# Rebalancing Vector and GpSimd work in a raw Bass two-layer conditioned block, and splitting the last output tile into pieces

A Trainium2 kernel in raw Bass, reviewed for correctness before it was run.

## The reference

~~~python
import numpy as np
import jax
import jax.numpy as jnp
def _softmax(x, axis=-1):
    return jax.nn.softmax(x, axis=axis)
def _gelu(x):
    return jax.nn.gelu(x, approximate=True)
def _silu(x):
    return jax.nn.silu(x)
def _sigmoid(x):
    return jax.nn.sigmoid(x)
def _layernorm(x, axis=-1, eps=1e-05):
    m = jnp.mean(x, axis=axis, keepdims=True)
    v = jnp.var(x, axis=axis, keepdims=True)
    return (x - m) / jnp.sqrt(v + eps)
def _scatter_add(tgt, idx, src, axis=0):
    return tgt.at[idx].add(src)
def _segment_sum(src, seg, n):
    return jax.ops.segment_sum(src, seg, n)
kernel_name = 'mk_cond_seq_d1_seqx_r4_0da689'
def setup_inputs(seed: int=0):
    np.random.seed(seed)
    _w = jnp.asarray
    def _rec_inputs():
        import jax
        import jax.numpy as jnp
        _rk = jax.random.key(seed)
        x = -0.000125 + 0.9999 * jax.random.normal(jax.random.fold_in(_rk, 1), (16, 256, 256), jnp.float32)
        _lenS = 256 - jax.random.randint(jax.random.fold_in(_rk, 7), (16,), 0, max(1, 256 // 4) + 1, jnp.int32)
        _lenS2 = 256 - jax.random.randint(jax.random.fold_in(_rk, 8), (16,), 0, max(1, 256 // 4) + 1, jnp.int32)
        condB_t = jax.random.uniform(jax.random.fold_in(_rk, 11), (16,), jnp.float32, 0.0, 0.983423)
        return (x, condB_t)
    x, condB_t = _rec_inputs()
    def _L0_cond_setup():
        import jax, jax.numpy as jnp
        import numpy as np
        import math
        B, S, D, E = (32, 256, 256, 128)
        def _layer_norm(x, gamma, beta, eps=1e-05):
            mean = jnp.mean(x, axis=(-2, -1), keepdims=True)
            var = jnp.mean(jnp.square(x - mean), axis=(-2, -1), keepdims=True)
            return (x - mean) * jax.lax.rsqrt(var + eps) * gamma + beta
        def _noise_encoding(t, channels):
            half = channels // 2
            freqs = jnp.exp(jnp.arange(half, dtype=jnp.float32) * (-math.log(10000.0) / (half - 1)))
            emb = 5000.0 * t[:, None] * freqs[None, :]
            return jnp.concatenate([jnp.sin(emb), jnp.cos(emb)], axis=1)
        key = jax.random.key(seed)
        ks = jax.random.split(key, 20)
        def lin(k, fan_in, shape):
            return jax.random.normal(k, shape, jnp.float32) / np.sqrt(fan_in)
        inp = {'x': jax.random.normal(ks[0], (B, S, D), jnp.float32), 't': jax.random.uniform(ks[1], (B,), jnp.float32), 'W1': lin(ks[2], E, (E, 4 * E)), 'b1': jnp.zeros((4 * E,), jnp.float32), 'W2': lin(ks[3], 4 * E, (4 * E, 4 * E)), 'b2': jnp.zeros((4 * E,), jnp.float32), 'Wsc': lin(ks[4], 4 * E, (4 * E, D)), 'bsc': jnp.zeros((D,), jnp.float32), 'Wsh': lin(ks[5], 4 * E, (4 * E, D)), 'bsh': jnp.zeros((D,), jnp.float32), 'gamma': jnp.ones((S, D), jnp.float32), 'beta': jnp.zeros((S, D), jnp.float32), 'W_in': lin(ks[6], D, (D, D)), 'b_in': jnp.zeros((D,), jnp.float32), 'W_out': lin(ks[7], D, (D, D)), 'b_out': jnp.zeros((D,), jnp.float32)}
        return inp
    _L0_cond_all = _L0_cond_setup()
    _L0_cond_in = {k: v for k, v in _L0_cond_all.items() if k in ('W1', 'b1', 'W2', 'b2', 'Wsc', 'bsc', 'Wsh', 'bsh', 'gamma', 'beta', 'W_in', 'b_in', 'W_out', 'b_out')}
    del _L0_cond_all
    return {'x': x, 'condB_t': condB_t, 'L0_cond_W1': _L0_cond_in['W1'], 'L0_cond_b1': _L0_cond_in['b1'], 'L0_cond_W2': _L0_cond_in['W2'], 'L0_cond_b2': _L0_cond_in['b2'], 'L0_cond_Wsc': _L0_cond_in['Wsc'], 'L0_cond_bsc': _L0_cond_in['bsc'], 'L0_cond_Wsh': _L0_cond_in['Wsh'], 'L0_cond_bsh': _L0_cond_in['bsh'], 'L0_cond_gamma': _L0_cond_in['gamma'], 'L0_cond_beta': _L0_cond_in['beta'], 'L0_cond_W_in': _L0_cond_in['W_in'], 'L0_cond_b_in': _L0_cond_in['b_in'], 'L0_cond_W_out': _L0_cond_in['W_out'], 'L0_cond_b_out': _L0_cond_in['b_out']}
def reference(x, condB_t, L0_cond_W1, L0_cond_b1, L0_cond_W2, L0_cond_b2, L0_cond_Wsc, L0_cond_bsc, L0_cond_Wsh, L0_cond_bsh, L0_cond_gamma, L0_cond_beta, L0_cond_W_in, L0_cond_b_in, L0_cond_W_out, L0_cond_b_out):
    import jax
    import jax.numpy as jnp
    def _L0_cond_ref(x, t, W1, b1, W2, b2, Wsc, bsc, Wsh, bsh, gamma, beta, W_in, b_in, W_out, b_out):
        import jax, jax.numpy as jnp
        import numpy as np
        import math
        B, S, D, E = (32, 256, 256, 128)
        def _layer_norm(x, gamma, beta, eps=1e-05):
            mean = jnp.mean(x, axis=(-2, -1), keepdims=True)
            var = jnp.mean(jnp.square(x - mean), axis=(-2, -1), keepdims=True)
            return (x - mean) * jax.lax.rsqrt(var + eps) * gamma + beta
        def _noise_encoding(t, channels):
            half = channels // 2
            freqs = jnp.exp(jnp.arange(half, dtype=jnp.float32) * (-math.log(10000.0) / (half - 1)))
            emb = 5000.0 * t[:, None] * freqs[None, :]
            return jnp.concatenate([jnp.sin(emb), jnp.cos(emb)], axis=1)
        h = _noise_encoding(t, E)
        h = jax.nn.silu(h @ W1 + b1)
        h = h @ W2 + b2
        scale = (h @ Wsc + bsc)[:, None, :]
        shift = (h @ Wsh + bsh)[:, None, :]
        out = jax.nn.silu(scale * _layer_norm(x, gamma, beta) + shift)
        out = out @ W_in + b_in
        out = jax.nn.silu(scale * _layer_norm(out, gamma, beta) + shift)
        out = out @ W_out + b_out
        return out + x
    x = _L0_cond_ref(x, condB_t, L0_cond_W1, L0_cond_b1, L0_cond_W2, L0_cond_b2, L0_cond_Wsc, L0_cond_bsc, L0_cond_Wsh, L0_cond_bsh, L0_cond_gamma, L0_cond_beta, L0_cond_W_in, L0_cond_b_in, L0_cond_W_out, L0_cond_b_out)
    return x
_drawn_inputs = setup_inputs
def setup_inputs(seed=0):
    import zlib
    import numpy as np
    out = dict(_drawn_inputs(seed))
    spreads = {'L0_cond_b1': (0.0, 0.1),
     'L0_cond_b2': (0.0, 0.1),
     'L0_cond_bsc': (0.0, 0.1),
     'L0_cond_bsh': (0.0, 0.1),
     'L0_cond_gamma': (1.0, 0.2),
     'L0_cond_beta': (0.0, 0.281),
     'L0_cond_b_in': (0.0, 0.1),
     'L0_cond_b_out': (0.0, 0.1)}
    factors = {}
    for name, (base, spread) in spreads.items():
        noise = np.random.default_rng([zlib.crc32(name.encode()), seed]).standard_normal(out[name].shape)
        drawn = base * np.exp(spread * noise) if base else spread * noise
        out[name] = jnp.asarray(drawn.astype(out[name].dtype))
    for name, factor in factors.items():
        out[name] = (out[name] * factor).astype(out[name].dtype)
    return out
~~~

## The kernel before

This version passed the check below.

~~~python
from contextlib import ExitStack
import math
import numpy as np
import concourse.bass as bass
from concourse import mybir
F32 = mybir.dt.float32
BF16 = mybir.dt.bfloat16
ALU = mybir.AluOpType
ACT = mybir.ActivationFunctionType
AX = mybir.AxisListType
P = 128
B, S, D = 16, 256, 256
E = 128
H = 4 * E
C = D // P
KH = H // P
BP = 2
NP = B // BP
EPS = 1e-5
assert C == 2
GROUPS = ((0, 1), (1, 2), (2, 3), (3, 5), (5, 7), (7, NP))
CHAIN_OF_STEP = {0: 2, 1: 3, 3: 4, 5: 5}
N_WARM = 12
POOL_ONLY = (4,)
PRODUCTS = ["Y0", "Y1"] + [f"{layer}{p + 2 if layer == 'Y' else p}" for p in range(NP - 2) for layer in "YO"] + [f"O{NP - 2}", f"O{NP - 1}"]
ACCUMULATORS = 3
WARM_AFTER = 4
WARM_BETWEEN = 2
TURN_1 = 6.25
TURN_2 = 17.0 / 512.0
TURN_3 = 2.0 * math.pi - TURN_1 - TURN_2
ROUND = 1.5 * 2.0 ** 23
PI_BELOW = 3.1415925
COL_B1, COL_B2, COL_BSC, COL_BSH, COL_BIN, COL_BOUT = 0, KH, 2 * KH, 2 * KH + C, 2 * KH + 2 * C, 2 * KH + 3 * C
N_BIAS = 2 * KH + 4 * C
COL_FREQ, COL_TURNS, COL_PHASE = 0, 1, 2
def build(nc, x, t, w1, w2, wsc, wsh, biases, gamma, beta, w_in, w_out, enc, out):
    with ExitStack() as ctx:
        def sb(name, shape, dt=F32):
            return ctx.enter_context(nc.sbuf_tensor(name, shape, dt))
        def sem(name):
            return ctx.enter_context(nc.semaphore(name))
        x_sb = sb("x_sb", [P, NP, C, BP, S])
        act1 = sb("act1", [P, NP, C, BP, S])
        act2 = sb("act2", [P, NP, C, BP, S])
        o_sb = sb("o_sb", [P, NP, C, BP, S])
        squares = sb("squares", [P, S], BF16)
        w1_sb = sb("w1_sb", [P, H])
        w2_sb = sb("w2_sb", [P, KH, H])
        wss_sb = sb("wss_sb", [P, KH, 2, D])
        win_sb = sb("win_sb", [P, C, D])
        wout_sb = sb("wout_sb", [P, C, D])
        gamma_sb = sb("gamma_sb", [P, C, S])
        beta_sb = sb("beta_sb", [P, C, S])
        bias_sb = sb("bias_sb", [P, N_BIAS])
        enc_sb = sb("enc_sb", [P, 3])
        t_sb = sb("t_sb", [P, B])
        mean_w = sb("mean_w", [P, P])
        wsum = sb("wsum", [P, C])
        wmean = sb("wmean", [P, C])
        minus_half = sb("minus_half", [P, B])
        zeros = sb("zeros", [P, 512], BF16)
        angle = sb("angle", [P, B])
        turns = sb("turns", [P, B])
        h0 = sb("h0", [P, B])
        h1 = sb("h1", [P, KH, B])
        h2 = sb("h2", [P, KH, B])
        cond = sb("cond", [P, 2, C, B])
        mean_b = sb("mean_b", [P, 1])
        b_in_c = sb("b_in_c", [P, C])
        bn = sb("bn", [P, B, 6])
        part = sb("part", [P, B, 2])
        dev = sb("dev", [P, B])
        dev2 = sb("dev2", [P, B])
        neg_m1 = sb("neg_m1", [P, B])
        var1 = sb("var1", [P, B])
        rstd1 = sb("rstd1", [P, B])
        rowsum = sb("rowsum", [P, NP, C, BP])
        shift2 = sb("shift2", [P, NP, C, BP])
        wrow = sb("wrow", [P, NP, C, BP])
        wrow_sum = sb("wrow_sum", [P, NP, BP])
        sumsq = sb("sumsq", [P, NP, C, BP])
        sumsq_sum = sb("sumsq_sum", [P, NP, BP])
        var2 = sb("var2", [P, NP, BP])
        rstd2 = sb("rstd2", [P, NP, BP])
        big = [ctx.enter_context(nc.psum_tensor(f"big{i}", [P, C, BP * S], F32)) for i in range(ACCUMULATORS)]
        stat1 = ctx.enter_context(nc.psum_tensor("stat1", [P, 512], F32))
        stat2 = ctx.enter_context(nc.psum_tensor("stat2", [P, 512], F32))
        t_in, enc_in, w1_in, bias_in, w2_in = sem("t_in"), sem("enc_in"), sem("w1_in"), sem("bias_in"), sem("w2_in")
        wsc_in, wsh_in, win_in, wout_in = sem("wsc_in"), sem("wsh_in"), sem("win_in"), sem("wout_in")
        gamma_in, beta_in = sem("gamma_in"), sem("beta_in")
        x_in = [sem(f"x_in{p}") for p in range(NP)]
        out_done = sem("out_done")
        enc_step = sem("enc_step")
        zeros_set, consts_set = sem("zeros_set"), sem("consts_set")
        h0_ready, h1_mm, h1_ready = sem("h0_ready"), sem("h1_mm"), sem("h1_ready")
        h2_mm, h2_ready, cond_mm, cond_ready = sem("h2_mm"), sem("h2_ready"), sem("cond_mm"), sem("cond_ready")
        wsum_ready, wmean_ready = sem("wsum_ready"), sem("wmean_ready")
        mean_b_mm, mean_b_ready, b_in_c_ready = sem("mean_b_mm"), sem("mean_b_ready"), sem("b_in_c_ready")
        bn_done, part_ready = sem("bn_done"), sem("part_ready")
        mean1_mm, dev_ready, dev2_ready = sem("mean1_mm"), sem("dev_ready"), sem("dev2_ready")
        negm1_ready, var1_mm, var1_ready = sem("negm1_ready"), sem("var1_mm"), sem("var1_ready")
        rstd1_ready, centred, scaled, z1_ready = sem("rstd1_ready"), sem("centred"), sem("scaled"), sem("z1_ready")
        scaled_first, z1_first_ready = sem("scaled_first"), sem("z1_first_ready")
        act1_ready, mean2_mm, y_mm = sem("act1_ready"), sem("mean2_mm"), sem("y_mm")
        wrow_ready, wrow_sum_ready, sumsq_sum_ready = sem("wrow_ready"), sem("wrow_sum_ready"), sem("sumsq_sum_ready")
        shift2_ready, squared, var2_mm, var2_ready = sem("shift2_ready"), sem("squared"), sem("var2_mm"), sem("var2_ready")
        rstd2_ready, weighted, z2_ready, act2_ready = sem("rstd2_ready"), sem("weighted"), sem("z2_ready"), sem("act2_ready")
        o_mm, o_ready = sem("o_mm"), sem("o_ready")
        def bias_col(col, k=0):
            return bias_sb[:, col + k:col + k + 1]
        def pool_batches(p):
            return range(BP) if p in POOL_ONLY else range(1, BP)
        def pool_count(p):
            return sum(len(pool_batches(q)) for q in range(p))
        def dve_count(p):
            return BP * p - pool_count(p)
        def y_slot(p):
            return big[PRODUCTS.index(f"Y{p}") % ACCUMULATORS]
        def o_slot(p):
            return big[PRODUCTS.index(f"O{p}") % ACCUMULATORS]
        def wait_accumulator(pe, name):
            n = PRODUCTS.index(name)
            if n >= ACCUMULATORS:
                last = PRODUCTS[n - ACCUMULATORS]
                q = int(last[1:])
                if last[0] == "Y":
                    pe.wait_ge(weighted, C * BP * (q + 1))
                else:
                    pe.wait_ge(o_ready, C * (q + 1))
        block = ctx.enter_context(nc.Block())
        @block.sync
        def _(sp):
            def load_x(p):
                sp.dma_start(x_sb[:, p], x[p]).then_inc(x_in[p], 16)
            sp.dma_start(t_sb[:], t.rearrange("(a b) -> a b", a=1).to_broadcast([P, B])).then_inc(t_in, 16)
            sp.dma_start(enc_sb[:], enc).then_inc(enc_in, 16)
            sp.dma_start(bias_sb[:], biases).then_inc(bias_in, 16)
            sp.dma_start(w1_sb[:], w1).then_inc(w1_in, 16)
            sp.dma_start(w2_sb[:], w2.rearrange("(k p) n -> p k n", p=P)).then_inc(w2_in, 16)
            load_x(0)
            sp.dma_start(wss_sb[:, :, 0, :], wsc.rearrange("(k p) n -> p k n", p=P)).then_inc(wsc_in, 16)
            sp.dma_start(wss_sb[:, :, 1, :], wsh.rearrange("(k p) n -> p k n", p=P)).then_inc(wsh_in, 16)
            load_x(1)
            sp.dma_start(gamma_sb[:], gamma).then_inc(gamma_in, 16)
            sp.dma_start(beta_sb[:], beta).then_inc(beta_in, 16)
            sp.dma_start(win_sb[:], w_in.rearrange("(k p) n -> p k n", p=P)).then_inc(win_in, 16)
            load_x(2)
            load_x(3)
            sp.dma_start(wout_sb[:], w_out.rearrange("(k p) n -> p k n", p=P)).then_inc(wout_in, 16)
            for p in range(4, NP):
                load_x(p)
            for p in range(NP):
                for c in range(C):
                    sp.wait_ge(o_ready, C * p + c + 1)
                    sp.dma_start(out[p, :, c], o_sb[:, p, c]).then_inc(out_done, 16)
            sp.wait_ge(out_done, 16 * C * NP)
        @block.gpsimd
        def _(pool):
            nc.gpsimd.memset(minus_half[:], -0.5)
            nc.gpsimd.memset(mean_w[:], 1.0 / P).then_inc(consts_set, 1)
            pool.wait_ge(consts_set, 1)
            def layer1_rstd(g):
                lo, hi = BP * GROUPS[g][0], BP * GROUPS[g][1]
                pool.wait_ge(var1_ready, g + 1)
                nc.gpsimd.tensor_tensor(rstd1[:, lo:hi], var1[:, lo:hi], minus_half[:, lo:hi], ALU.pow).then_inc(rstd1_ready, 1)
            def layer1_input(p):
                if p == 0:
                    pool.wait_ge(gamma_in, 16)
                    pool.wait_ge(beta_in, 16)
                for n, b in enumerate(pool_batches(p)):
                    pool.wait_ge(centred, pool_count(p) + n + 1)
                    nc.gpsimd.tensor_tensor(act1[:, p, :, b], act1[:, p, :, b], gamma_sb[:], ALU.mult).then_inc(scaled, 1)
                for n, b in enumerate(pool_batches(p)):
                    pool.wait_ge(scaled, pool_count(p) + n + 1)
                    nc.gpsimd.tensor_tensor(act1[:, p, :, b], act1[:, p, :, b], beta_sb[:], ALU.add).then_inc(z1_ready, 1)
            def layer2_rstd(p):
                pool.wait_ge(var2_ready, p + 1)
                nc.gpsimd.tensor_tensor(rstd2[:, p], var2[:, p], minus_half[:, 0:BP], ALU.pow).then_inc(rstd2_ready, 1)
            for p in range(3):
                layer1_rstd(p)
                layer1_input(p)
            layer1_rstd(3)
            for p in range(NP):
                if CHAIN_OF_STEP.get(p + 1, 0) > 3:
                    layer1_rstd(CHAIN_OF_STEP[p + 1])
                layer2_rstd(p)
                if p + 3 < NP:
                    layer1_input(p + 3)
        @block.scalar
        def _(act):
            nc.scalar.preload_act_table_set("silu_and_others")
            act.wait_ge(enc_step, 8)
            nc.scalar.activation(h0[:], angle[:], ACT.Sin).then_inc(h0_ready, 1)
            act.wait_ge(h1_mm, 1)
            act.wait_ge(bias_in, 16)
            for k in range(KH):
                nc.scalar.activation(h1[:, k], big[0][:, 0, k * B:(k + 1) * B], ACT.Silu,
                                     bias=bias_col(COL_B1, k)).then_inc(h1_ready, 1)
            def modulated_silu(buf, p, b, c, **kw):
                i = BP * p + b
                return nc.scalar.activation(buf[:, c, b], buf[:, c, b], ACT.Silu, bias=cond[:, 1, c, i:i + 1],
                                            scale=cond[:, 0, c, i:i + 1], **kw)
            def activate1(p):
                act.wait_ge(z1_ready, pool_count(p + 1))
                act.wait_ge(z1_first_ready, dve_count(p + 1))
                for c in range(C):
                    for b in range(BP):
                        modulated_silu(act1[:, p], p, b, c,
                                       accum_out=rowsum[:, p, c, b:b + 1]).then_inc(act1_ready, 1)
            def square2(p):
                act.wait_ge(shift2_ready, p + 1)
                for c in range(C):
                    act.wait_ge(y_mm, C * p + c + 1)
                    for b in range(BP):
                        if C * BP * p + BP * c + b:
                            act.wait_ge(squared, C * BP * p + BP * c + b)
                        nc.scalar.activation(squares[:], y_slot(p)[:, c, b * S:(b + 1) * S], ACT.Square,
                                             bias=shift2[:, p, c, b:b + 1],
                                             accum_out=sumsq[:, p, c, b:b + 1]).then_inc(squared, 1)
            def activate2(p):
                for b in range(BP):
                    act.wait_ge(z2_ready, BP * p + b + 1)
                    for c in range(C):
                        modulated_silu(act2[:, p], p, b, c).then_inc(act2_ready, 1)
            act.wait_ge(cond_ready, 1)
            activate1(0)
            activate1(1)
            for p in range(NP):
                square2(p)
                if p > 0:
                    activate2(p - 1)
                if p + 2 < NP:
                    activate1(p + 2)
            activate2(NP - 1)
        @block.vector
        def _(dve):
            nc.vector.memset(zeros[:], 0.0).then_inc(zeros_set, 1)
            dve.wait_ge(t_in, 16)
            dve.wait_ge(enc_in, 16)
            nc.vector.tensor_scalar(angle[:], t_sb[:], 5000.0, enc_sb[:, COL_FREQ:COL_FREQ + 1],
                                    ALU.mult, ALU.mult).then_inc(enc_step, 1)
            dve.wait_ge(enc_step, 1)
            nc.vector.tensor_scalar(turns[:], angle[:], 1.0 / (2.0 * math.pi), enc_sb[:, COL_TURNS:COL_TURNS + 1],
                                    ALU.mult, ALU.add).then_inc(enc_step, 1)
            dve.wait_ge(enc_step, 2)
            nc.vector.tensor_scalar(turns[:], turns[:], ROUND, -ROUND, ALU.add, ALU.add).then_inc(enc_step, 1)
            for n, part_of_turn in enumerate((TURN_1, TURN_2, TURN_3)):
                dve.wait_ge(enc_step, 3 + n)
                nc.vector.scalar_tensor_tensor(angle[:], turns[:], -part_of_turn, angle[:],
                                               ALU.mult, ALU.add).then_inc(enc_step, 1)
            dve.wait_ge(enc_step, 6)
            nc.vector.tensor_scalar(angle[:], angle[:], enc_sb[:, COL_PHASE:COL_PHASE + 1], PI_BELOW,
                                    ALU.add, ALU.min).then_inc(enc_step, 1)
            dve.wait_ge(enc_step, 7)
            nc.vector.tensor_scalar(angle[:], angle[:], -PI_BELOW, None, ALU.max).then_inc(enc_step, 1)
            def stats1(p):
                dve.wait_ge(x_in[p], 16)
                for b in range(BP * p, BP * (p + 1)):
                    nc.vector.bn_stats(bn[:, b], x_sb[:, p, :, b % BP]).then_inc(bn_done, 1)
                for b in range(BP * p, BP * (p + 1)):
                    dve.wait_ge(bn_done, b + 1)
                    nc.vector.bn_aggr(part[:, b], bn[:, b]).then_inc(part_ready, 1)
            def stats1_deviation(g):
                lo, hi = BP * GROUPS[g][0], BP * GROUPS[g][1]
                dve.wait_ge(mean1_mm, g + 1)
                nc.vector.tensor_tensor(dev[:, lo:hi], part[:, lo:hi, 0], stat1[:, lo:hi], ALU.subtract).then_inc(dev_ready, 1)
                nc.vector.tensor_scalar(neg_m1[:, lo:hi], stat1[:, lo:hi], -1.0, None, ALU.mult).then_inc(negm1_ready, 1)
                dve.wait_ge(dev_ready, g + 1)
                nc.vector.tensor_tensor(dev2[:, lo:hi], dev[:, lo:hi], dev[:, lo:hi], ALU.mult).then_inc(dev2_ready, 1)
            def stats1_variance(g):
                lo, hi = BP * GROUPS[g][0], BP * GROUPS[g][1]
                dve.wait_ge(var1_mm, g + 1)
                nc.vector.tensor_scalar(var1[:, lo:hi], stat1[:, lo:hi], EPS, None, ALU.add).then_inc(var1_ready, 1)
            def group_of(p):
                return next(n for n, (lo, hi) in enumerate(GROUPS) if lo <= p < hi)
            def centre1(p):
                dve.wait_ge(rstd1_ready, group_of(p) + 1)
                dve.wait_ge(negm1_ready, group_of(p) + 1)
                for b in pool_batches(p):
                    i = BP * p + b
                    nc.vector.tensor_scalar(act1[:, p, :, b], x_sb[:, p, :, b], neg_m1[:, i:i + 1], rstd1[:, i:i + 1],
                                            ALU.add, ALU.mult).then_inc(centred, 1)
            def weigh_first(p):
                if p == 0:
                    dve.wait_ge(gamma_in, 16)
                    dve.wait_ge(beta_in, 16)
                dve.wait_ge(negm1_ready, group_of(p) + 1)
                nc.vector.scalar_tensor_tensor(act1[:, p, :, 0], x_sb[:, p, :, 0], neg_m1[:, BP * p:BP * p + 1], gamma_sb[:],
                                               ALU.add, ALU.mult).then_inc(scaled_first, 1)
                dve.wait_ge(rstd1_ready, group_of(p) + 1)
                dve.wait_ge(scaled_first, dve_count(p + 1))
                nc.vector.scalar_tensor_tensor(act1[:, p, :, 0], act1[:, p, :, 0], rstd1[:, BP * p:BP * p + 1], beta_sb[:],
                                               ALU.mult, ALU.add).then_inc(z1_first_ready, 1)
            def mean2_partial(p):
                dve.wait_ge(act1_ready, C * BP * (p + 1))
                nc.vector.tensor_tensor(wrow[:, p], rowsum[:, p], wmean[:].unsqueeze(2).to_broadcast([P, C, BP]),
                                        ALU.mult).then_inc(wrow_ready, 1)
                dve.wait_ge(wrow_ready, p + 1)
                nc.vector.tensor_tensor(wrow_sum[:, p], wrow[:, p, 0], wrow[:, p, 1], ALU.add).then_inc(wrow_sum_ready, 1)
            def mean_shift2(p):
                dve.wait_ge(mean2_mm, p + 1)
                nc.vector.tensor_tensor(shift2[:, p], b_in_c[:].unsqueeze(2).to_broadcast([P, C, BP]),
                                        stat2[:, 0:BP].unsqueeze(1).to_broadcast([P, C, BP]),
                                        ALU.subtract).then_inc(shift2_ready, 1)
            def variance2(p):
                dve.wait_ge(var2_mm, p + 1)
                nc.vector.tensor_scalar(var2[:, p], stat2[:, 0:BP], float(P) / (S * D), EPS,
                                        ALU.mult, ALU.add).then_inc(var2_ready, 1)
            def sum_squares2(p):
                dve.wait_ge(squared, C * BP * (p + 1))
                nc.vector.tensor_tensor(sumsq_sum[:, p], sumsq[:, p, 0], sumsq[:, p, 1], ALU.add).then_inc(sumsq_sum_ready, 1)
            def weight2(p):
                for c in range(C):
                    for b in range(BP):
                        nc.vector.scalar_tensor_tensor(act2[:, p, c, b], y_slot(p)[:, c, b * S:(b + 1) * S],
                                                       shift2[:, p, c, b:b + 1], gamma_sb[:, c],
                                                       ALU.add, ALU.mult).then_inc(weighted, 1)
            def normalise2(p):
                dve.wait_ge(rstd2_ready, p + 1)
                dve.wait_ge(weighted, C * BP * (p + 1))
                for b in range(BP):
                    nc.vector.scalar_tensor_tensor(act2[:, p, :, b], act2[:, p, :, b], rstd2[:, p, b:b + 1],
                                                   beta_sb[:], ALU.mult, ALU.add).then_inc(z2_ready, 1)
            def finish(p):
                for c in range(C):
                    dve.wait_ge(o_mm, C * p + c + 1)
                    nc.vector.scalar_tensor_tensor(o_sb[:, p, c].rearrange("q b s -> q (b s)"), o_slot(p)[:, c],
                                                   bias_col(COL_BOUT, c),
                                                   x_sb[:, p, c].rearrange("q b s -> q (b s)"),
                                                   ALU.add, ALU.add).then_inc(o_ready, 1)
            stats1(0)
            stats1_deviation(0)
            stats1_variance(0)
            dve.wait_ge(bias_in, 16)
            dve.wait_ge(h2_mm, 1)
            nc.vector.tensor_tensor(h2[:], big[1][:, 0, 0:KH * B].rearrange("p (k b) -> p k b", k=KH),
                                    bias_sb[:, COL_B2:COL_B2 + KH].unsqueeze(2).to_broadcast([P, KH, B]),
                                    ALU.add).then_inc(h2_ready, 1)
            centre1(0)
            stats1(1)
            weigh_first(0)
            stats1_deviation(1)
            dve.wait_ge(mean_b_mm, 1)
            nc.vector.tensor_scalar(mean_b[:], stat2[:, 0:1], 1.0 / C, None, ALU.mult).then_inc(mean_b_ready, 1)
            dve.wait_ge(win_in, 16)
            nc.vector.tensor_reduce(wsum[:], win_sb[:], AX.X, ALU.add).then_inc(wsum_ready, 1)
            dve.wait_ge(mean_b_ready, 1)
            nc.vector.tensor_scalar(b_in_c[:], bias_sb[:, COL_BIN:COL_BIN + C], mean_b[:, 0:1], None,
                                    ALU.subtract).then_inc(b_in_c_ready, 1)
            dve.wait_ge(wsum_ready, 1)
            nc.vector.tensor_scalar(wmean[:], wsum[:], float(P) / (S * D), None, ALU.mult).then_inc(wmean_ready, 1)
            stats1(2)
            stats1_variance(1)
            dve.wait_ge(cond_mm, 1)
            nc.vector.tensor_tensor(cond[:].rearrange("p a c b -> p (a c) b"),
                                    big[2][:, 0, 0:2 * C * B].rearrange("p (k b) -> p k b", k=2 * C),
                                    bias_sb[:, COL_BSC:COL_BSC + 2 * C].unsqueeze(2).to_broadcast([P, 2 * C, B]),
                                    ALU.add).then_inc(cond_ready, 1)
            stats1_deviation(2)
            centre1(1)
            weigh_first(1)
            dve.wait_ge(wmean_ready, 1)
            dve.wait_ge(b_in_c_ready, 1)
            mean2_partial(0)
            stats1(3)
            stats1_variance(2)
            mean_shift2(0)
            stats1(4)
            centre1(2)
            mean2_partial(1)
            weigh_first(2)
            mean_shift2(1)
            stats1_deviation(3)
            sum_squares2(0)
            stats1(5)
            weight2(0)
            stats1_variance(3)
            variance2(0)
            mean2_partial(2)
            centre1(3)
            normalise2(0)
            mean_shift2(2)
            sum_squares2(1)
            weigh_first(3)
            weight2(1)
            centre1(4)
            variance2(1)
            mean2_partial(3)
            stats1(6)
            normalise2(1)
            mean_shift2(3)
            stats1_deviation(4)
            sum_squares2(2)
            weight2(2)
            stats1_variance(4)
            variance2(2)
            finish(0)
            stats1(7)
            mean2_partial(4)
            centre1(5)
            weigh_first(5)
            sum_squares2(3)
            normalise2(2)
            weight2(3)
            for p in range(4, NP):
                mean_shift2(p)
                if CHAIN_OF_STEP.get(p):
                    stats1_deviation(CHAIN_OF_STEP[p])
                finish(p - 3)
                if CHAIN_OF_STEP.get(p):
                    stats1_variance(CHAIN_OF_STEP[p])
                variance2(p - 1)
                if p + 2 < NP:
                    centre1(p + 2)
                    if p + 2 not in POOL_ONLY:
                        weigh_first(p + 2)
                if p + 1 < NP:
                    mean2_partial(p + 1)
                normalise2(p - 1)
                sum_squares2(p)
                weight2(p)
            variance2(NP - 1)
            finish(NP - 3)
            normalise2(NP - 1)
            finish(NP - 2)
            finish(NP - 1)
        @block.tensor
        def _(pe):
            def warm(n):
                for _ in range(n):
                    nc.tensor.matmul(big[2][:, 1], zeros[:, 0:P], zeros[:], start=True, stop=True)
            def mean1(g):
                lo, hi = BP * GROUPS[g][0], BP * GROUPS[g][1]
                if g > 0:
                    pe.wait_ge(var1_ready, g)
                pe.wait_ge(part_ready, hi)
                nc.tensor.matmul(stat1[:, lo:hi], mean_w[:], part[:, lo:hi, 0], start=True, stop=True).then_inc(mean1_mm, 1)
            def variance1(g):
                lo, hi = BP * GROUPS[g][0], BP * GROUPS[g][1]
                pe.wait_ge(negm1_ready, g + 1)
                pe.wait_ge(dev2_ready, g + 1)
                nc.tensor.matmul(stat1[:, lo:hi], mean_w[:], part[:, lo:hi, 1], start=True, stop=False)
                nc.tensor.matmul(stat1[:, lo:hi], mean_w[:], dev2[:, lo:hi], start=False, stop=True).then_inc(var1_mm, 1)
            def product(acc, w, act_in, c, chunk_wait=None):
                for k in range(C):
                    if chunk_wait is not None:
                        chunk_wait(k)
                    mm = nc.tensor.matmul(acc[:, c], w[:, k, c * P:(c + 1) * P],
                                          act_in[:, k].rearrange("p b s -> p (b s)"),
                                          start=(k == 0), stop=(k == C - 1))
                return mm
            def mean2(p):
                pe.wait_ge(wrow_sum_ready, p + 1)
                if p == 0:
                    pe.wait_ge(mean_b_ready, 1)
                elif p == 1:
                    pe.wait_ge(shift2_ready, 1)
                else:
                    pe.wait_ge(var2_ready, p - 1)
                nc.tensor.matmul(stat2[:, 0:BP], mean_w[:], wrow_sum[:, p], start=True, stop=True).then_inc(mean2_mm, 1)
            def variance2(p):
                if p < NP - 1:
                    pe.wait_ge(shift2_ready, p + 2)
                else:
                    pe.wait_ge(var2_ready, p)
                pe.wait_ge(sumsq_sum_ready, p + 1)
                nc.tensor.matmul(stat2[:, 0:BP], mean_w[:], sumsq_sum[:, p], start=True, stop=True).then_inc(var2_mm, 1)
            def layer2(p, c):
                if c == 0:
                    wait_accumulator(pe, f"O{p}")
                    pe.wait_ge(act2_ready, C * BP * (p + 1))
                    if p == 0:
                        pe.wait_ge(wout_in, 16)
                product(o_slot(p), wout_sb, act2[:, p], c).then_inc(o_mm, 1)
            pe.wait_ge(zeros_set, 1)
            warm(N_WARM)
            pe.wait_ge(h0_ready, 1)
            pe.wait_ge(w1_in, 16)
            for n in range(KH):
                mm = nc.tensor.matmul(big[0][:, 0, n * B:(n + 1) * B], w1_sb[:, n * P:(n + 1) * P], h0[:], start=True, stop=True)
            mm.then_inc(h1_mm, 1)
            warm(4)
            pe.wait_ge(h1_ready, KH)
            pe.wait_ge(w2_in, 16)
            pe.wait_ge(consts_set, 1)
            for n in range(KH):
                for k in range(KH):
                    mm = nc.tensor.matmul(big[1][:, 0, n * B:(n + 1) * B], w2_sb[:, k, n * P:(n + 1) * P], h1[:, k],
                                          start=(k == 0), stop=(k == KH - 1))
                warm(WARM_BETWEEN)
                if n == 1:
                    mean1(0)
                if n == 2:
                    variance1(0)
            mm.then_inc(h2_mm, 1)
            pe.wait_ge(bias_in, 16)
            for c in range(C):
                mm = nc.tensor.matmul(stat2[:, 0:1], mean_w[:], bias_col(COL_BIN, c), start=(c == 0), stop=(c == C - 1))
            mm.then_inc(mean_b_mm, 1)
            warm(2)
            pe.wait_ge(h2_ready, 1)
            pe.wait_ge(wsc_in, 16)
            pe.wait_ge(wsh_in, 16)
            for n in range(2 * C):
                for k in range(KH):
                    mm = nc.tensor.matmul(big[2][:, 0, n * B:(n + 1) * B], wss_sb[:, k, n // C, (n % C) * P:(n % C + 1) * P],
                                          h2[:, k], start=(k == 0), stop=(k == KH - 1))
                if n < 2 * C - 1:
                    warm(WARM_BETWEEN)
                if n == 1:
                    mean1(1)
                if n == 2:
                    variance1(1)
            mm.then_inc(cond_mm, 1)
            warm(WARM_AFTER)
            pe.wait_ge(win_in, 16)
            mean1(2)
            pe.wait_ge(cond_ready, 1)
            for p in range(NP):
                wait_accumulator(pe, f"Y{p}")
                product(y_slot(p), win_sb, act1[:, p], 0,
                        lambda k: pe.wait_ge(act1_ready, C * BP * p + BP * (k + 1))).then_inc(y_mm, 1)
                if p == 0:
                    variance1(2)
                elif CHAIN_OF_STEP.get(p):
                    mean1(CHAIN_OF_STEP[p])
                mean2(p)
                product(y_slot(p), win_sb, act1[:, p], 1).then_inc(y_mm, 1)
                if p > 0 and CHAIN_OF_STEP.get(p):
                    variance1(CHAIN_OF_STEP[p])
                if p > 0:
                    variance2(p - 1)
                if p >= 2:
                    layer2(p - 2, 0)
                    if p == NP - 1:
                        variance2(p)
                    layer2(p - 2, 1)
            for p in range(NP - 2, NP):
                layer2(p, 0)
                layer2(p, 1)
def kernel(x, condB_t, L0_cond_W1, L0_cond_b1, L0_cond_W2, L0_cond_b2, L0_cond_Wsc, L0_cond_bsc, L0_cond_Wsh,
           L0_cond_bsh, L0_cond_gamma, L0_cond_beta, L0_cond_W_in, L0_cond_b_in, L0_cond_W_out, L0_cond_b_out):
    import concourse.bacc as bacc
    from concourse.bass_utils import run_bass_kernel_spmd
    def cols(a):
        return np.asarray(a).reshape(-1, P).T
    def features_first(a):
        return np.ascontiguousarray(np.asarray(a).T.reshape(C, P, S).transpose(1, 0, 2))
    half = E // 2
    freqs = np.exp(np.arange(half, dtype=np.float32) * np.float32(-math.log(10000.0) / (half - 1)))
    enc = np.zeros((P, 3), np.float32)
    enc[:, COL_FREQ] = np.tile(freqs, 2)
    enc[half:, COL_TURNS] = 0.25
    enc[half:, COL_PHASE] = math.pi / 2
    arrays = {
        "x": np.ascontiguousarray(np.asarray(x).reshape(NP, BP, S, C, P).transpose(0, 4, 3, 1, 2)),
        "t": np.ascontiguousarray(condB_t),
        "w1": np.ascontiguousarray(L0_cond_W1),
        "w2": np.ascontiguousarray(L0_cond_W2),
        "wsc": np.ascontiguousarray(L0_cond_Wsc),
        "wsh": np.ascontiguousarray(L0_cond_Wsh),
        "biases": np.ascontiguousarray(np.concatenate(
            [cols(a) for a in (L0_cond_b1, L0_cond_b2, L0_cond_bsc, L0_cond_bsh, L0_cond_b_in, L0_cond_b_out)], axis=1)),
        "gamma": features_first(L0_cond_gamma),
        "beta": features_first(L0_cond_beta),
        "w_in": np.ascontiguousarray(L0_cond_W_in),
        "w_out": np.ascontiguousarray(L0_cond_W_out),
        "enc": enc,
    }
    nc = bacc.Bacc("TRN2", target_bir_lowering=False, num_devices=1)
    args = {n: nc.dram_tensor(f"{n}_dram", a.shape, mybir.dt.from_np(a.dtype), kind="ExternalInput").ap()
            for n, a in arrays.items()}
    out = nc.dram_tensor("out_dram", (NP, P, C, BP, S), F32, kind="ExternalOutput").ap()
    build(nc, out=out, **args)
    r = run_bass_kernel_spmd(nc, [{f"{n}_dram": a for n, a in arrays.items()}], core_ids=[0])
    got = r.results[0]["out_dram"]
    return np.ascontiguousarray(got.transpose(0, 3, 4, 2, 1)).reshape(B, S, D)
~~~

## The change

The change shortens the pipeline's critical path and its tail. Batch pair 5 joins pair 4 in having its layer-1 affine input built on GpSimd after a Vector centring pass. Several steps move so that `layer2_rstd(0)`, `normalise2(0)`, `mean_shift2(4)` and the last variance are issued earlier. The final output chunk is cut into two one-batch pieces, the second in a free accumulator, so that the last matmul, bias-and-residual add and store overlap.

~~~diff
--- before.py
+++ after.py
@@ -20,9 +20,9 @@
 assert C == 2
 GROUPS = ((0, 1), (1, 2), (2, 3), (3, 5), (5, 7), (7, NP))
 CHAIN_OF_STEP = {0: 2, 1: 3, 3: 4, 5: 5}
 N_WARM = 12
-POOL_ONLY = (4,)
+POOL_ONLY = (4, 5)
 PRODUCTS = ["Y0", "Y1"] + [f"{layer}{p + 2 if layer == 'Y' else p}" for p in range(NP - 2) for layer in "YO"] + [f"O{NP - 2}", f"O{NP - 1}"]
 ACCUMULATORS = 3
 WARM_AFTER = 4
 WARM_BETWEEN = 2
@@ -127,8 +127,12 @@
                 if last[0] == "Y":
                     pe.wait_ge(weighted, C * BP * (q + 1))
                 else:
                     pe.wait_ge(o_ready, C * (q + 1))
+        pieces = [(p, c, b, n) for p in range(NP) for c in range(C)
+                  for b, n in (((0, BP),) if (p, c) != (NP - 1, C - 1) else tuple((b, 1) for b in range(BP)))]
+        def piece_slot(p, b, n):
+            return o_slot(NP - 3) if (p, b, n) == (NP - 1, BP - 1, 1) else o_slot(p)
         block = ctx.enter_context(nc.Block())
         @block.sync
         def _(sp):
             def load_x(p):
@@ -149,13 +153,12 @@
             load_x(3)
             sp.dma_start(wout_sb[:], w_out.rearrange("(k p) n -> p k n", p=P)).then_inc(wout_in, 16)
             for p in range(4, NP):
                 load_x(p)
-            for p in range(NP):
-                for c in range(C):
-                    sp.wait_ge(o_ready, C * p + c + 1)
-                    sp.dma_start(out[p, :, c], o_sb[:, p, c]).then_inc(out_done, 16)
-            sp.wait_ge(out_done, 16 * C * NP)
+            for n_done, (p, c, b, n) in enumerate(pieces):
+                sp.wait_ge(o_ready, n_done + 1)
+                sp.dma_start(out[p, :, c, b:b + n], o_sb[:, p, c, b:b + n]).then_inc(out_done, 16)
+            sp.wait_ge(out_done, 16 * len(pieces))
         @block.gpsimd
         def _(pool):
             nc.gpsimd.memset(minus_half[:], -0.5)
             nc.gpsimd.memset(mean_w[:], 1.0 / P).then_inc(consts_set, 1)
@@ -179,13 +182,14 @@
                 nc.gpsimd.tensor_tensor(rstd2[:, p], var2[:, p], minus_half[:, 0:BP], ALU.pow).then_inc(rstd2_ready, 1)
             for p in range(3):
                 layer1_rstd(p)
                 layer1_input(p)
-            layer1_rstd(3)
             for p in range(NP):
                 if CHAIN_OF_STEP.get(p + 1, 0) > 3:
                     layer1_rstd(CHAIN_OF_STEP[p + 1])
                 layer2_rstd(p)
+                if p == 0:
+                    layer1_rstd(3)
                 if p + 3 < NP:
                     layer1_input(p + 3)
         @block.scalar
         def _(act):
@@ -322,14 +326,15 @@
                 for b in range(BP):
                     nc.vector.scalar_tensor_tensor(act2[:, p, :, b], act2[:, p, :, b], rstd2[:, p, b:b + 1],
                                                    beta_sb[:], ALU.mult, ALU.add).then_inc(z2_ready, 1)
             def finish(p):
-                for c in range(C):
-                    dve.wait_ge(o_mm, C * p + c + 1)
-                    nc.vector.scalar_tensor_tensor(o_sb[:, p, c].rearrange("q b s -> q (b s)"), o_slot(p)[:, c],
-                                                   bias_col(COL_BOUT, c),
-                                                   x_sb[:, p, c].rearrange("q b s -> q (b s)"),
-                                                   ALU.add, ALU.add).then_inc(o_ready, 1)
+                for n_done, (q, c, b, n) in enumerate(pieces):
+                    if q == p:
+                        dve.wait_ge(o_mm, n_done + 1)
+                        nc.vector.scalar_tensor_tensor(o_sb[:, p, c, b:b + n].rearrange("q b s -> q (b s)"),
+                                                       piece_slot(p, b, n)[:, c, b * S:(b + n) * S], bias_col(COL_BOUT, c),
+                                                       x_sb[:, p, c, b:b + n].rearrange("q b s -> q (b s)"),
+                                                       ALU.add, ALU.add).then_inc(o_ready, 1)
             stats1(0)
             stats1_deviation(0)
             stats1_variance(0)
             dve.wait_ge(bias_in, 16)
@@ -377,10 +382,10 @@
             weight2(0)
             stats1_variance(3)
             variance2(0)
             mean2_partial(2)
+            normalise2(0)
             centre1(3)
-            normalise2(0)
             mean_shift2(2)
             sum_squares2(1)
             weigh_first(3)
             weight2(1)
@@ -398,14 +403,15 @@
             finish(0)
             stats1(7)
             mean2_partial(4)
             centre1(5)
-            weigh_first(5)
             sum_squares2(3)
             normalise2(2)
+            mean_shift2(4)
             weight2(3)
             for p in range(4, NP):
-                mean_shift2(p)
+                if p > 4:
+                    mean_shift2(p)
                 if CHAIN_OF_STEP.get(p):
                     stats1_deviation(CHAIN_OF_STEP[p])
                 finish(p - 3)
                 if CHAIN_OF_STEP.get(p):
@@ -416,14 +422,18 @@
                     if p + 2 not in POOL_ONLY:
                         weigh_first(p + 2)
                 if p + 1 < NP:
                     mean2_partial(p + 1)
-                normalise2(p - 1)
-                sum_squares2(p)
+                if p < NP - 1:
+                    normalise2(p - 1)
+                    sum_squares2(p)
+                else:
+                    sum_squares2(p)
+                    normalise2(p - 1)
+                    variance2(p)
                 weight2(p)
-            variance2(NP - 1)
+            normalise2(NP - 1)
             finish(NP - 3)
-            normalise2(NP - 1)
             finish(NP - 2)
             finish(NP - 1)
         @block.tensor
         def _(pe):
@@ -441,14 +451,15 @@
                 pe.wait_ge(negm1_ready, g + 1)
                 pe.wait_ge(dev2_ready, g + 1)
                 nc.tensor.matmul(stat1[:, lo:hi], mean_w[:], part[:, lo:hi, 1], start=True, stop=False)
                 nc.tensor.matmul(stat1[:, lo:hi], mean_w[:], dev2[:, lo:hi], start=False, stop=True).then_inc(var1_mm, 1)
-            def product(acc, w, act_in, c, chunk_wait=None):
+            def product(acc, w, act_in, c, chunk_wait=None, batches=(0, BP)):
+                b, n = batches
                 for k in range(C):
                     if chunk_wait is not None:
                         chunk_wait(k)
-                    mm = nc.tensor.matmul(acc[:, c], w[:, k, c * P:(c + 1) * P],
-                                          act_in[:, k].rearrange("p b s -> p (b s)"),
+                    mm = nc.tensor.matmul(acc[:, c, b * S:(b + n) * S], w[:, k, c * P:(c + 1) * P],
+                                          act_in[:, k, b:b + n].rearrange("p b s -> p (b s)"),
                                           start=(k == 0), stop=(k == C - 1))
                 return mm
             def mean2(p):
                 pe.wait_ge(wrow_sum_ready, p + 1)
@@ -471,9 +482,13 @@
                     wait_accumulator(pe, f"O{p}")
                     pe.wait_ge(act2_ready, C * BP * (p + 1))
                     if p == 0:
                         pe.wait_ge(wout_in, 16)
-                product(o_slot(p), wout_sb, act2[:, p], c).then_inc(o_mm, 1)
+                for q, c_piece, b, n in pieces:
+                    if (q, c_piece) == (p, c):
+                        if piece_slot(p, b, n) is not o_slot(p):
+                            pe.wait_ge(o_ready, C * (NP - 2))
+                        product(piece_slot(p, b, n), wout_sb, act2[:, p], c, batches=(b, n)).then_inc(o_mm, 1)
             pe.wait_ge(zeros_set, 1)
             warm(N_WARM)
             pe.wait_ge(h0_ready, 1)
             pe.wait_ge(w1_in, 16)
~~~

## The check

The check is the build for the chip, then a run in the instruction-level simulator with its race detector on. The run must end, and the outputs must be finite and agree with the reference within bounds. The ways it can end:

A. it passes
B. a data race: two accesses to the same memory (SBUF, PSUM or DRAM) that nothing orders, a PSUM bank conflict among them
C. a semaphore race: a wait that different increments can meet, or an increment or clear that is not ordered with a wait and can change what the wait sees
D. deadlock or hang: instructions wait on each other for ever, whether the build finds the cycle, the simulator stops, or the run times out
E. NaN or inf turns up in an output or on the way
F. wrong values: finite, but they differ from the reference by more than the check allows
G. a read of memory that was never written or still holds another tile's data, or an access out of bounds
H. the build refuses the kernel: no space, an operand or instruction that the hardware rules do not allow, or a check of the builder such as low-precision accumulation
I. the chip stops the program with an error

## The review, before the run

**Split output pieces (least trusted place).** `pieces` holds 17 entries: one per (p, c), except (7, 1), which gives (0,1) and (1,1). The tensor engine increments `o_mm` in that order, `finish` waits `n_done + 1`, and SP waits `o_ready` at `n_done + 1`. The final wait is `16 * len(pieces)` = 272 for 17 stores. The older waits of the form `C * (q + 1)` only concern q ≤ 4, where the numbering is unchanged.

**Accumulator for piece 16.** By `PRODUCTS`, O5 is index 13 (slot 1), O6 is in slot 2 and O7 in slot 0. Piece 15 goes to `big[0][:, 1, 0:256]` and piece 16 to `big[1][:, 1, 256:512]`.
- Each `c` of a `big` tensor is one 2 KiB bank, so Vector reading piece 15 while the tensor engine writes piece 16 touches different banks.
- The previous reader of `big[1]` is `finish(5)`. `pe.wait_ge(o_ready, C * (NP - 2))` is 12, exactly the pieces of p = 0..5. Nothing later uses slot 1.
- `start=True` clears written-bits for a whole bank, and no open group shares either bank.
- Producer and consumer both use `[:, c, b * S:(b + n) * S]`. The store slice `[P, n, S]` matches on both sides.

**POOL_ONLY = (4, 5).** `pool_count` is 0,1,2,3,4,6,8,9,10 for p = 0..8; `dve_count` is 0,1,2,3,4,4,4,5,6.
- `centre1(5)` brings `centred` to 8, and `layer1_input(5)` waits 7 and 8.
- `activate1(5)` waits `z1_ready` 8 and `z1_first_ready` 4. `weigh_first(5)` is removed, and the loop calls only 6 and 7, which wait `scaled_first` 5 and 6. The counts agree.

**GpSimd order.** `layer1_rstd(3)` now follows `layer2_rstd(0)`, and the `> 3` test does not issue it twice. On Vector, `variance2(0)` and `normalise2(0)` come before `centre1(3)`, the first wait on `rstd1_ready` 4. No cycle forms.

**`mean_shift2(4)` before `weight2(3)`.** It needs the tensor engine's `mean2(4)`, which follows the first half of Y4. That needs `o_ready` 2 from `finish(0)`, `act1` of pair 4, `wrow_sum_ready` 5 and `var2_ready` 3. Earlier, layer2(1) needs `weighted` 12 and `act2_ready` 8. Vector has issued its share of all these already. O2, which waits for `weighted` 16, comes after `mean2(4)`.

**The `stat2` bank.** The Vector order is still shift p, variance p−1, shift p+1. The guards `shift2_ready >= p + 2` and `var2_ready >= p - 1` still alternate writer and reader. `variance2(7)` on the tensor engine waits for `var2_ready` 7 and `sumsq_sum_ready` 8.

**Last trip.** Vector's `variance2(7)` now precedes `weight2(7)`. The tensor engine issues it after layer2(5, 0), which needs `weighted` 28 and `act2_ready` 24, supplied by trip 6. `sum_squares2(7)` has already run. `normalise2(7)` then waits `rstd2_ready` 8 and `weighted` 32, both reachable. `finish(5)` moving behind it holds nothing up: layer2(6) waits only for `o_ready` 10, from `finish(4)`.

**PSUM reads by two engines.** `weight2(p)` still follows `sum_squares2(p)`, whose wait on `squared` shows that ScalarE's reads are over. The same path orders the `shift2` scalar, because `square2` waits `shift2_ready`.

**Shapes and numerics.** Slices of length one keep their dimension, so `"q b s -> q (b s)"` still merges. Splitting a matmul along its moving columns changes no sums. Pair 5 takes the same formula as pair 4, with only fp32 rounding differences. No new buffer is read before it is written, and every `o_sb` piece is stored once.

Chances: A 94%, B 2%, C 1%, D 1%, E 0.3%, F 0.7%, G 0.3%, H 0.5%, I 0.2%.

Forecast: A

## The result

The version passed the check.

## An earlier try

An earlier version of this change failed with a data race:

~~~text
PsumBankConflict: PSUM bank conflict (core 0): DVE READ(big0) and the earlier PE WRITE(big0) both use PSUM bank 1, partitions 0-31, and nothing orders them: the earlier instruction is PE instruction #174 and engine DVE is only synchronized with PE instructions through #172. Two engines may not access one 2048-byte PSUM bank within the same 32-partition quadrant at the same time, reads included and whether or not their bytes overlap (here partitions 0-127 on PE and 0-127 on DVE): the bank is one single-ported RAM per partition and the hardware does not arbitrate. On trn2 the NEFF runs to completion and NRT reports TRAINIUM_NC_ERROR_TYPE_PSUM_COLLISION (NRT_EXEC_COMPLETED_WITH_ERR, code 1004), a colliding read can return corrupted data and a colliding Activation or DVE write is mostly dropped; measured for every pairing of a PE write, an Activation read or write and a DVE read or write in one block, clean across quadrants and across banks. Order the two with a semaphore wait, or put them on different banks. (neuron-cc's scheduler fences such pairs, in a pass concourse does not run; Tile serializes the accesses to each PSUM bank.)
[cut]
~~~

From that version to this one:

~~~diff
--- before.py
+++ after.py
@@ -130,6 +130,8 @@
                     pe.wait_ge(o_ready, C * (q + 1))
         pieces = [(p, c, b, n) for p in range(NP) for c in range(C)
                   for b, n in (((0, BP),) if (p, c) != (NP - 1, C - 1) else tuple((b, 1) for b in range(BP)))]
+        def piece_slot(p, b, n):
+            return o_slot(NP - 3) if (p, b, n) == (NP - 1, BP - 1, 1) else o_slot(p)
         block = ctx.enter_context(nc.Block())
         @block.sync
         def _(sp):
@@ -329,7 +331,7 @@
                     if q == p:
                         dve.wait_ge(o_mm, n_done + 1)
                         nc.vector.scalar_tensor_tensor(o_sb[:, p, c, b:b + n].rearrange("q b s -> q (b s)"),
-                                                       o_slot(p)[:, c, b * S:(b + n) * S], bias_col(COL_BOUT, c),
+                                                       piece_slot(p, b, n)[:, c, b * S:(b + n) * S], bias_col(COL_BOUT, c),
                                                        x_sb[:, p, c, b:b + n].rearrange("q b s -> q (b s)"),
                                                        ALU.add, ALU.add).then_inc(o_ready, 1)
             stats1(0)
@@ -483,7 +485,9 @@
                         pe.wait_ge(wout_in, 16)
                 for q, c_piece, b, n in pieces:
                     if (q, c_piece) == (p, c):
-                        product(o_slot(p), wout_sb, act2[:, p], c, batches=(b, n)).then_inc(o_mm, 1)
+                        if piece_slot(p, b, n) is not o_slot(p):
+                            pe.wait_ge(o_ready, C * (NP - 2))
+                        product(piece_slot(p, b, n), wout_sb, act2[:, p], c, batches=(b, n)).then_inc(o_mm, 1)
             pe.wait_ge(zeros_set, 1)
             warm(N_WARM)
             pe.wait_ge(h0_ready, 1)
~~~

## Which parts matter

Each of these was run through the same check:

- the change without its part at lines 153 to 183 (from `for p in range(NP):`) of the kernel before: failed with a data race ("RaceCondition: Single-core race (core 0) / WRITE(rstd1) without proper synchronization with prior op WRITE(rstd1) which is Pool instruction #17, but this WRITE is only synchronized with Pool instructions through #15. / Prior Instruction I-130 :  PL TensorTensor wait:S[var1_ready]>=4 out=[dt.float32@rstd1_set+6:[[16, 128], [1, 4]]] in=[dt.float32@var1_set+6:[[16, 128], [1, 4]], dt.float32@minus_half_set+6:[[16, 128], [1, 4]]] op=AluOpType.pow  update:S[rstd1_ready]++1")
- the change without its part at lines 188 to 331 (from `if p + 3 < NP:`) of the kernel before: deadlocked ("DeadlockException: Deadlock detected! / simulate(): machine quiescent with 17 timeline(s) still parked — deadlock: /   core 0 I-134: parked on SemWait { wait: SyncWait { sync_type: semaphore, id: 144, ant_name: Some("centred"), wait_mode: sem_ge_imm, wait_value: Some(4), wait_reg: None }, receive_overhead_ns: 35 }")
- the change without its part at lines 449 to 475 (from `mm = nc.tensor.matmul(acc[:, c], w[:, k, c * P:(c + 1) * P],`) of the kernel before: deadlocked ("DeadlockException: Deadlock detected! / simulate(): machine quiescent with 6 timeline(s) still parked — deadlock: /   core 0 I-1027: parked on DeviceAcquire { device: Engine { engine: DVE, component: WAIT_STAGE }, role: OTHER, parts: DeviceParts { mask: 65535, mode: 0 } }")

## Why

The riskiest place is the split last chunk, and the earlier try decides it. There both one-batch pieces of pair 7, chunk 1 went to `o_slot(p)`. `PRODUCTS` puts O7 at index 15, so that is `big[0]`, and `[:, 1]` is one 2 KiB bank. Vector could read the first piece after its own `o_mm` while the tensor engine wrote the second into the same bank. The tool reported `PsumBankConflict` on `big0`, bank 1, with the PE write two instructions past what Vector had waited for. A piece is two matmuls, so that gap fits one unfenced piece. Disjoint columns did not help.

`piece_slot` now sends the second piece to `o_slot(NP - 3)`: O5 has index 13, hence `big[1]`. Vector reads through the same `piece_slot(p, b, n)`, so writer and reader agree. O5 is still being evacuated late, because `finish(NP - 3)` now follows `normalise2(NP - 1)`. The fence is `pe.wait_ge(o_ready, C * (NP - 2))`, which is 12. Pairs 0 to 5 have two pieces each, so 12 means that `finish(5)` has read both banks. Without that wait, the new matmul could meet the read of O5 in `big[1][:, 1]` (not run).

The counts are 17 pieces. The tensor engine gives 17 increments of `o_mm`, `finish` waits up to 17, and SP waits 17 on `o_ready` and 272 on `out_done`. The run without lines 449 to 475 shows the slip: the old `layer2` gives one increment per chunk, 16 in all. Vector's last `finish` piece needs 17, and nothing later on the tensor engine supplies it. The run deadlocked on Vector's wait stage, which fits.

`layer1_rstd(3)` must be issued exactly once. Without lines 153 to 183 it stays before the loop and also runs inside it. The second write of `rstd1` is unordered with the first; offset 6 and four columns in the message are group (3, 5). Without lines 188 to 331 it is never issued. In code order, GpSimd runs `layer2_rstd(0)` and then `layer1_input(3)`, whose first wait is `centred` 4. Vector's `centre1(3)`, which would give it, waits first for `rstd1_ready` 4. The next `layer1_rstd`, for group 4, comes later on GpSimd than `layer1_input(3)`. So each waits on the other, which fits the wait on `centred` 4 that the tool reports.

`POOL_ONLY = (4, 5)` moves both totals together. `pool_count(6)` is 8 and `dve_count(6)` is 4, and the explicit `weigh_first(5)` is removed. Keeping that call would make `scaled_first` and `z1_first_ready` one too high, and Vector and GpSimd would both write batch 0 of pair 5 (not run).

`mean_shift2(4)` moves before `weight2(3)`. The tensor engine's `mean2(4)` needs `wrow_sum_ready` 5 and `var2_ready` 3, and Vector issues both earlier. The guard `if p > 4` prevents a second call, which would raise `shift2_ready` too far and weaken the `stat2` guards (not run).

The passing run shows that these orders, and the early last `variance2(p)`, build, end and agree. The evidence does not isolate the Vector reorderings, the `POOL_ONLY` change or the 12 of the new wait. The first two left-out runs show that the two halves of the `layer1_rstd(3)` move belong together, not that its new place is needed. No timing is shown, so a gain in speed is open.

## On a chip

The earlier conflict was found by the simulator; the Trainium skill's PSUM page says that the chip does not arbitrate such a collision and ends with status 1004, with wrong reads possible. The fence and the separate bank close that case by the code, but nothing shown is a chip run of this version, and its speed there is unmeasured.

## The review in hindsight

The forecast was right, and the step that decided it was the bank argument: "Each `c` of a `big` tensor is one 2 KiB bank, so Vector reading piece 15 while the tensor engine writes piece 16 touches different banks." The earlier try failed at exactly that point with both pieces in one bank. The review also worked out the other half of the move, namely who last read `big[1]`, and counted `o_ready` 12 as the end of `finish(5)`.

The note that "the `> 3` test does not issue it twice" concerns the same hazard as the run in which a second `layer1_rstd(3)`, there left in place before the loop, raced on `rstd1`. The count of 17 on both sides of `o_mm` matches the run that hung with only 16 increments.

One sentence is too short: "layer2(6) waits only for `o_ready` 10". `layer2` also waits for `act2_ready` at `C * BP * (p + 1)`, which is 28 for pair 6. That count comes from `activate2(6)`, fed by `normalise2(6)`, which Vector issues before `finish(5)`, so the conclusion stands.

## What to carry to other kernels

When one output tile is split so that evacuation overlaps the next matmul, check banks and not columns: two pieces in one PSUM bank and the same 32-partition quadrant conflict as soon as one engine reads while the other writes. If a piece moves to an older accumulator, find that bank's last reader and count the semaphore value that proves it done. When increments become per piece, recount every producer and every wait, and when a step moves within an engine's program, check that it is issued exactly once: here, issuing it twice gave an unordered write, and leaving it out gave a deadlock.
